# A change to a kernel

A Trainium2 kernel in raw Bass. Each change is traced through the code before it is run; then its result is given, and at the end why.

## The inputs

From the reference program:

~~~python
kernel_name = 'mk_adaln_attn_ffn_d2_seqx_r8_6e4ce1'
~~~

The reference program's inputs, by name, type and shape:

~~~text
x: float32 [8, 256, 128]
cond_1024: float32 [8, 128]
L0_cond_WQ_w: float32 [128, 1024]
L0_cond_WQ_b: float32 [1024]
L0_cond_WK_w: float32 [128, 1024]
L0_cond_WK_b: float32 [1024]
L0_cond_WV_w: float32 [128, 1024]
L0_cond_WV_b: float32 [1024]
L0_cond_WO_w: float32 [1024, 128]
L0_cond_WO_b: float32 [128]
L0_attn_Wqkv: float32 [128, 3072]
L0_attn_Wout: float32 [1024, 128]
L0_attn_bout: float32 [128]
L0_cond2_W_ir: float32 [128, 128]
L0_cond2_W_iz: float32 [128, 128]
L0_cond2_W_in: float32 [128, 128]
L0_cond2_b_ir: float32 [128]
L0_cond2_b_iz: float32 [128]
L0_cond2_b_in: float32 [128]
L0_cond2_W_hr: float32 [128, 128]
L0_cond2_W_hz: float32 [128, 128]
L0_cond2_W_hn: float32 [128, 128]
L0_cond2_b_hn: float32 [128]
L0_ffn_router_w: float32 [8, 128]
L0_ffn_W1: float32 [8, 128, 512]
L0_ffn_b1: float32 [8, 512]
L0_ffn_W2: float32 [8, 512, 128]
L0_ffn_b2: float32 [8, 128]
L1_cond_W: float32 [128, 256]
L1_cond_b: float32 [128]
L1_cond_alpha: float32 [128]
L1_attn_w_q12: float32 [128, 256]
L1_attn_w_k12: float32 [128, 256]
L1_attn_w_v: float32 [128, 128]
L1_attn_lambda_q1: float32 [128]
L1_attn_lambda_k1: float32 [128]
L1_attn_lambda_q2: float32 [128]
L1_attn_lambda_k2: float32 [128]
L1_cond2_weight: float32 [128, 128]
L1_ffn_gate_w: float32 [8, 128]
L1_ffn_wg: float32 [8, 512, 128]
L1_ffn_wu: float32 [8, 512, 128]
L1_ffn_wd: float32 [8, 128, 512]
~~~

## The kernel

This version passes the check below. Parts that the changes do not touch are left out, as marked.

~~~python
from contextlib import ExitStack
import concourse.bass as bass
from concourse import mybir
F32 = mybir.dt.float32
BF16 = mybir.dt.bfloat16
I32 = mybir.dt.int32
ACT = mybir.ActivationFunctionType
ALU = mybir.AluOpType
AX = mybir.AxisListType
P = 128
B, T, D = 8, 256, 128
TOK = B * T
NBLK = TOK // P
HEADS, HD = 16, 64
INNER = HEADS * HD
NC = INNER // P
# ... lines 17 to 33 left out
    def sb(name, shape, dt=F32):
        return ctx.enter_context(nc.sbuf_tensor(name, shape, dt))
    n.sb = sb
# ... lines 37 to 63 left out
def setup(nc, n, a, wq, wk, wv, wo):
# ... lines 65 to 68 left out
    with ExitStack() as local:
# ... lines 70 to 77 left out
        with nc.Block() as block:
# ... lines 79 to 117 left out
            def _(pe):
                pe.wait_ge(ident_done, 1)
                for _ in range(3):
                    nc.tensor.matmul(turn[1][:, :, :], n.ident[:, :], n.ident[:, :].unsqueeze(1).broadcast_to([P, 4, P]),
# ... lines 122 to 131 left out
def local_attention(nc, n, a, yB, wq, wk, wv, wo, wqkv, wout):
    J = 3
    GB = 2
    W = GB * T
    NG = B // GB
    STEPS = NG * NC
    LAG = NC + 2
    NK = LAG + 2
    R = 32
    HR = HEADS
    SCALE = float(HD) ** -0.5
    with ExitStack() as local:
        def sb(name, shape, dt=F32):
            return local.enter_context(nc.sbuf_tensor(name, shape, dt))
        def ps(name, shape, dt=F32):
            return local.enter_context(nc.psum_tensor(name, shape, dt))
# ... lines 148 to 151 left out
        pick = sb("pick", [2 * 3 * HR, J, NC, 2, HD], BF16)
# ... lines 153 to 160 left out
        qb = [sb(f"qb{i}", [P, W]) for i in range(3)]
        kb = sb("kb", [P, NK, GB, T + 2])
        prod = [sb(f"prod{i}", [P, J, W]) for i in range(2)]
        sc_sb = sb("sc_sb", [P, W])
# ... lines 165 to 169 left out
        probT = sb("probT", [2 * 3 * HR, 2, W], BF16)
        p0T = sb("p0T", [HEADS, W])
        term = [sb(f"term{i}", [P, J, W]) for i in range(2)]
        pair = [sb(f"pair{i}", [P, W]) for i in range(2)]
        pj = [ps(f"pj{i}", [P, W]) for i in range(2)]
        bc = [ps(f"bc{i}", [P, W]) for i in range(2)]
        sc = ps("sc", [P, W])
        y_ps = ps("y_ps", [P, W])
        tok = ps("tok", [P, W])
        tr = ps("tr", [2 * 3 * HR, 2, W], BF16)
# ... lines 180 to 191 left out
        with nc.Block() as block:
            @block.sync
            def _(sp):
                sp.dma_start(wqkv[:, :], a["L0_attn_Wqkv"]).then_inc(n.load_linear, 16)
                sp.dma_start(wout[:, :, :], a["L0_attn_Wout"].rearrange("(c p) d -> p c d", p=P)).then_inc(n.load_linear, 16)
                for i, key in enumerate(("L0_cond2_W_ir", "L0_cond2_W_iz", "L0_cond2_W_in",
                                         "L0_cond2_W_hr", "L0_cond2_W_hz", "L0_cond2_W_hn")):
                    sp.dma_start(n.gru_w[:, i, :], a[key]).then_inc(n.load_later, 16)
                for i, key in enumerate(("L0_cond2_b_hn", "L0_cond2_b_ir", "L0_cond2_b_iz", "L0_cond2_b_in")):
# ... lines 201 to 207 left out
            def _(pool):
                pool.memset(pick[:, :, :, :, :], 0.0).then_inc(const_a, 1)
                done = 1
                for j in range(J):
                    for part in range(3):
                        pool.wait_ge(const_a, done)
                        pool.affine_select(out=pick[:, j, :, :, :], in_=pick[:, j, :, :, :], compare_op=ALU.not_equal,
                                           fill=1.0, base=-HR * part - 3 * HR * (j % 2), pattern=[[-2, NC], [-1, 2], [0, HD]],
# ... lines 216 to 218 left out
            def _(pe):
                nc.tensor.matmul(y_ps[:, :], n.ident[:, :], n.ident[:, :].unsqueeze(1).broadcast_to([P, 4, P]), start=True, stop=True)
                pe.wait_ge(n.load_local, 64)
                for i, w in enumerate((wk, wv)):
# ... lines 223 to 226 left out
                def project(s, i):
                    if s >= STEPS:
                        return
                    g, c = divmod(s, NC)
                    k = 2 * s + i
                    if k >= 2:
                        pe.wait_ge(proj_kept, k - 1)
                    w = (wq, wk)[i]
                    nc.tensor.matmul(pj[k % 2][:, :], w[:, P * c:P * c + P], n.xB[:, W * g:W * g + W],
                                     start=True, stop=True).then_inc(proj_done, 1)
                def turn_wq(half):
                    for i in range(4):
                        c = 4 * half + i
                        mm = nc.tensor.transpose(bc[half][:, P * i:P * i + P], wq[:, P * c:P * c + P], n.ident[:, :])
# ... lines 241 to 254 left out
                def turn_cond_values(half):
                    if half == 0:
                        pe.wait_ge(wav_kept, 1)
                        pe.wait_ge(wq_kept, 2)
                    for i in range(4):
                        b = 4 * half + i
                        mm = nc.tensor.transpose(bc[half][0:HEADS, P * i:P * i + P], wavT[:, b, :], n.ident[:, :])
# ... lines 262 to 268 left out
                def scores(s, j):
                    if s >= STEPS:
                        return
                    g, c = divmod(s, NC)
# ... lines 273 to 310 left out
                def spread_probs(u, j):
                    if not 0 <= u < STEPS:
                        return
                    g, c = divmod(u, NC)
# ... lines 315 to 325 left out
                def project_out(u):
                    if not 0 <= u < STEPS:
                        return
                    g, c = divmod(u, NC)
# ... lines 330 to 344 left out
                project(0, 0)
                project(0, 1)
                turn_wq(0)
                project(1, 0)
                turn_wq(1)
                project(1, 1)
                pe.wait_ge(cond_split, 2)
                pe.wait_ge(const_done, 2)
                for s in range(STEPS + LAG + 1):
                    u = s - LAG
                    project(s + 2, 0)
                    if s % NC == 2 and 1 <= s // NC <= NG:
                        project(s + 2, 1)
# ... lines 358 to 361 left out
                    else:
                        spread_probs(u, 0)
                        project(s + 2, 1)
# ... lines 365 to 376 left out
                    if s % NC == 0 and 1 <= s // NC <= NG:
# ... lines 378 to 384 left out
            def _(act):
# ... lines 386 to 401 left out
                def keep_wq(half):
                    act.wait_ge(wq_turned, half + 1)
                    nc.scalar.activation(wqT[:, 4 * half:4 * half + 4, :].rearrange("p c d -> p (c d)"), bc[half][:, :],
                                         ACT.Copy).then_inc(wq_kept, 1)
                def keep_cond_values(half):
                    act.wait_ge(av_turned, half + 1)
                    nc.scalar.activation(av_wo[:, 4 * half:4 * half + 4, :].rearrange("p b d -> p (b d)"),
                                         bc[half][0:HEADS, :], ACT.Copy).then_inc(av_kept, 1)
# ... lines 410 to 430 left out
                def keep_y(g):
                    act.wait_ge(y_part, NC * (g + 1))
                    nc.scalar.activation(yB[:, W * g:W * g + W], y_ps[:, :], ACT.Identity,
# ... lines 434 to 438 left out
                for s in range(STEPS + LAG + 1):
                    after, at = divmod(s, NC)
                    if at == 0 and 1 <= after <= NG:
                        keep_scores(after - 1)
                    if at == 2 and 1 <= after <= NG:
# ... lines 444 to 449 left out
                    if at == 0 and 1 <= after <= NG:
# ... lines 451 to 454 left out
            def _(dve):
# ... lines 456 to 466 left out
                for h in range(2):
                    last = nc.vector.memset(headsel[HD * h:HD * h + HD, R + h:R + h + 1], 1.0)
                last.then_inc(const_done, 1)
                dve.wait_ge(cond_proj, 2)
                for i, (dst, b0) in enumerate(((akT, bk0), (avT, bv0))):
                    src = pj[i][:, 0:NC * B].rearrange("p (c b) -> p c b", b=B)
                    bias = n.cols[:, b0:b0 + NC].unsqueeze(2).broadcast_to([P, NC, B])
                    nc.vector.tensor_tensor(dst[:, :, :], src, bias, ALU.add).then_inc(cond_kept, 1)
                dve.wait_ge(cond_kept, 2)
                for dst, src, scale in ((akZ, akT, SCALE), (avZ, avT, 1.0)):
                    for h in range(2):
                        at = slice(HD * h, HD * h + HD)
                        last = nc.vector.tensor_scalar(dst[at, :, :, h], src[at, :, :], scale, None, ALU.mult)
                    last.then_inc(cond_split, 1)
                def product(s):
# ... lines 482 to 488 left out
                    q = qb[s % 3][:, :].rearrange("p (b t) -> p b t", b=GB).unsqueeze(1).broadcast_to([P, J, GB, T])
# ... lines 490 to 495 left out
                def keep_cond_keys():
                    dve.wait_ge(gq_done, 1)
                    for dst, src in ((gq[:, :, :], tok[:, 0:P]), (grow[:, :, :], tok[0:1, P:2 * P])):
                        last = nc.vector.tensor_copy(dst[:, :, 0:HR].rearrange("p b (c h) -> p b c h", h=2),
                                                     src.rearrange("p (c b h) -> p b c h", b=B, h=2))
                    last.then_inc(gq_kept, 1)
# ... lines 502 to 509 left out
                def soft_shift(g):
                    dve.wait_ge(soft, 9 * g + 1)
                    flat = tok[:, :].rearrange("p (i j e) -> p i j e", j=J + 1, e=R)[:, :, :, 0:HR]
                    nc.vector.tensor_tensor(s_sh[:, :, :, :], flat, s_max[:, :, :].unsqueeze(2).broadcast_to(wide),
# ... lines 514 to 518 left out
                def soft_reciprocal(g):
                    dve.wait_ge(soft, 9 * g + 3)
                    nc.vector.reciprocal(s_rec[:, :, :], s_sum[:, :, :]).then_inc(soft, 1)
                def soft_scale(g):
# ... lines 523 to 526 left out
                    nc.vector.tensor_tensor(prob[:, :, :, :], s_exp[:, :, 1:J + 1, :],
                                            s_rec[:, :, :].unsqueeze(2).broadcast_to([P, 4, J, HR]), ALU.mult).then_inc(soft, 1)
# ... lines 529 to 561 left out
                for s in range(STEPS + LAG + 1):
                    u = s - LAG
                    after, at = divmod(s, NC)
                    g = after - 1 if 1 <= after <= NG else None
# ... lines 566 to 580 left out
                        part_high(g)
                    if s == 1:
                        keep_cond_products()
                    if s == 2:
                        keep_cond_keys()
                    if s == 3:
                        keep_cond_bias()
                    if g is not None and at == 0:
                        soft_max(g)
                    weighted(u, 2)
                    if split:
                        part_rest(g)
                        part_middle(g)
                    if g is not None and at == 0:
                        soft_shift(g)
                    pair_terms(u)
                    if split:
                        part_last(g)
                        part_low(g)
def linear_attention(nc, n, yB, wqkv, wout):
    SEG = T // P
    EPS = 1e-6
    PIECES = 12
    ELU = 8
    W = P + 2
    GROUPS = ((0, 1, 2), (3, 4, 5), (6, 7))
    NG = len(GROUPS)
    with ExitStack() as local:
        def sb(name, shape, dt=F32):
            return local.enter_context(nc.sbuf_tensor(name, shape, dt))
        def ps(name, shape):
            return local.enter_context(nc.psum_tensor(name, shape, F32))
        def sem(name):
            return local.enter_context(nc.semaphore(name))
        kk = [sb(f"kk{i}", [P, SEG, INNER]) for i in range(2)]
        vv = [sb(f"vv{i}", [P, SEG, NC, 2, HD + 1]) for i in range(2)]
# ... lines 617 to 630 stand in the diff
        elu_done = sem("l_elu"); v_kept = sem("l_v"); kv_done = sem("l_kv"); kv_kept = sem("l_kv_kept")
        att_done = sem("l_att"); rec_step = sem("l_rec"); normed = sem("l_normed")
        turned = sem("l_turned"); turned_kept = sem("l_turned_kept"); out_done = sem("l_out"); added = sem("l_added")
        def kind(i):
            if i >= ELU:
                return "v", i - ELU
            return ("k", "q")[i // 2 % 2], 2 * (i // 4) + i % 2
        def elu_target(b, i):
            what, j = kind(i)
            if what == "k":
                return kk[b % 2][:, j // 2, 512 * (j % 2):512 * (j % 2) + 512]
            return qq[b % 2][:, 2 * j:2 * j + 2, :].rearrange("p c t -> p (c t)")
        bias_high = sb("bias_high", [2 * SPLIT + E, 4, P], BF16)
        bias_rest = sb("bias_rest", [2 * SPLIT + E, 4, P])
        bias_split = sem("bias_split")
        with nc.Block() as block:
            @block.gpsimd
            def _(pool):
                pool.wait_ge(n.load_later, n.later_loads)
                done = 0
                for width, count, at in ((1, 4, 0), (E, 1, 4)):
                    for part in range(3):
                        rows = slice(SPLIT * part, SPLIT * part + width)
                        value = n.gru_b[rows, :, :] if at == 0 else n.b2[rows, :].unsqueeze(1)
                        high, rest = bias_high[rows, 0:count, :], bias_rest[rows, 0:count, :]
                        for _ in range(part):
                            pool.tensor_copy(high, value).then_inc(bias_split, 1)
                            done += 1
                            pool.wait_ge(bias_split, done)
                            pool.tensor_tensor(rest, value, high, ALU.subtract).then_inc(bias_split, 1)
                            done += 1
                            pool.wait_ge(bias_split, done)
                            value = rest
                        pool.tensor_copy(n.bias_parts[rows, at:at + count, :], value).then_inc(bias_split, 1)
                        done += 1
            @block.tensor
            def _(pe):
                pe.wait_ge(n.load_linear, 32)
                def project(b, i):
                    if b >= B:
                        return
                    g = PIECES * b + i
                    if g >= 2:
                        pe.wait_ge(piece_kept, g - 1)
                    what, j = kind(i)
                    if what == "q":
                        for c in range(2):
                            c0 = (2 * j + c) * P
                            mm = nc.tensor.matmul(pj[g % 2][:, T * c:T * c + T], wqkv[:, c0:c0 + P],
                                                  yB[:, T * b:T * b + T], start=True, stop=True)
                    else:
                        at = T * b + P * (j // 2)
                        c0 = INNER * (1 if what == "k" else 2) + 512 * (j % 2)
                        mm = nc.tensor.matmul(pj[g % 2][:, :], yB[:, at:at + P], wqkv[:, c0:c0 + 512],
                                              start=True, stop=True)
                    mm.then_inc(proj_done, 1)
                def key_values(b, j):
                    g = 2 * b + j
                    if g >= 2:
                        pe.wait_ge(kv_kept, g - 1)
                    for k in range(NC // 2):
                        c = NC // 2 * j + k
                        for i in range(SEG):
                            for h in range(2):
                                at = P * c + HD * h
                                mm = nc.tensor.matmul(kv_ps[j][HD * h:HD * h + HD, k, :], kk[b % 2][:, i, at:at + HD],
                                                      vv[b % 2][:, i, c, h, :], start=(i == 0), stop=(i == SEG - 1))
                    mm.then_inc(kv_done, 1)
                def attend(b, j):
                    i, grp = divmod(j, NG)
                    g = 2 * NG * b + j
                    pe.wait_ge(kv_kept, 2 * b + (1, 2, 2)[grp])
# ... lines 703 to 710 stand in the diff
                    pe.wait_ge(normed, 2 * NG * b + NG * i + (2, 3)[half])
                    if 4 * b + j >= 1:
                        pe.wait_ge(turned_kept, 4 * b + j)
                    for k in range(4):
                        c = 4 * half + k
                        mm = nc.tensor.transpose(t_ps[:, k, :], heads[:, i, P * c:P * c + P], n.ident[:, :])
                    mm.then_inc(turned, 1)
                def outputs(b):
                    pe.wait_ge(turned_kept, 4 * (b + 1))
                    if b >= 1:
                        pe.wait_ge(added, b)
                    for c in range(NC):
                        mm = nc.tensor.matmul(out_ps[:, :], wout[:, c, :], headsT[:, c, :], start=(c == 0), stop=(c == NC - 1))
                    mm.then_inc(out_done, 1)
                pe.wait_ge(const, 1)
                for i in range(PIECES):
                    project(0, i)
                for b in range(B):
                    pe.wait_ge(elu_done, ELU * (b + 1))
                    pe.wait_ge(v_kept, 4 * (b + 1))
                    for i in range(2):
# ... lines 732 to 747 stand in the diff
                    turn(b, 3)
                    project(b + 1, 10)
                    project(b + 1, 11)
                    outputs(b)
            @block.scalar
            def _(act):
                act.wait_ge(const, 1)
                def keep(b, i):
                    if b >= B:
                        return
                    g = PIECES * b + i
                    act.wait_ge(proj_done, g + 1)
                    if i >= ELU:
                        j = i - ELU
                        if b >= 2:
                            act.wait_ge(kv_done, 2 * (b - 1))
                        out = vv[b % 2][:, j // 2, 4 * (j % 2):4 * (j % 2) + 4, :, 0:HD]
                        nc.scalar.activation(out, pj[g % 2][:, :].rearrange("p (c h f) -> p c h f", h=2, f=HD), ACT.Copy).then_inc(piece_kept, 1)
                        act.wait_ge(piece_kept, g + 1)
                        act.sem_inc(v_kept, 1)
                        return
                    e = ELU * b + i
                    if e >= 2:
                        act.wait_ge(elu_done, e - 1)
                    nc.scalar.activation(ex[e % 2][:, :], pj[g % 2][:, :], ACT.Exp).then_inc(elu_in, 1)
                    nc.scalar.activation(rl[e % 2][:, :], pj[g % 2][:, :], ACT.Relu).then_inc(elu_in, 1)
                    act.wait_ge(elu_in, 2 * (e + 1))
                    act.sem_inc(piece_kept, 1)
                def keep_turned(b, j):
                    i, half = divmod(j, 2)
                    act.wait_ge(turned, 4 * b + j + 1)
                    if b >= 1 and j == 0:
                        act.wait_ge(out_done, b)
                    nc.scalar.activation(headsT[:, 4 * half:4 * half + 4, P * i:P * i + P], t_ps[:, :, :],
                                         ACT.Copy).then_inc(turned_kept, 1)
                for i in range(PIECES):
                    keep(0, i)
                for b in range(B):
                    for i in range(6):
                        keep(b + 1, i)
                    keep_turned(b, 0)
                    keep(b + 1, 6)
                    keep_turned(b, 1)
                    keep(b + 1, 7)
                    keep(b + 1, 8)
                    keep_turned(b, 2)
                    keep(b + 1, 9)
                    keep_turned(b, 3)
                    keep(b + 1, 10)
                    keep(b + 1, 11)
            @block.vector
            def _(dve):
                for i in range(2):
                    nc.vector.memset(vv[i][:, :, :, :, HD:HD + 1], 1.0)
                nc.vector.memset(kv[:, :, :], 0.0).then_inc(const, 1)
                dve.wait_ge(const, 1)
                def elu(b, e):
                    if b >= B:
                        return
                    g = ELU * b + e
                    dve.wait_ge(elu_in, 2 * (g + 1))
                    if b >= 2 and e == 0:
                        dve.wait_ge(kv_done, 2 * (b - 1))
                    if b >= 2 and e == 2:
                        dve.wait_ge(att_done, 2 * NG * (b - 1))
                    nc.vector.scalar_tensor_tensor(elu_target(b, e), ex[g % 2][:, :], 1.0, rl[g % 2][:, :],
                                                   ALU.min, ALU.add).then_inc(elu_done, 1)
                def keep_key_values(b, j):
                    dve.wait_ge(kv_done, 2 * b + j + 1)
# ... lines 817 to 839 stand in the diff
                    dve.wait_ge(out_done, b + 1)
                    bout = ROWS["bout"][0]
                    x = n.xT[:, :].rearrange("p (t b) -> p b t", b=B)[:, b]
                    nc.vector.scalar_tensor_tensor(x, out_ps[:, :], n.cols[:, bout:bout + 1], n.xB[:, T * b:T * b + T],
                                                   ALU.add, ALU.add).then_inc(added, 1)
                for e in range(ELU):
                    elu(0, e)
                for b in range(B):
                    keep_key_values(b, 0)
                    keep_key_values(b, 1)
                    elu(b + 1, 0)
                    elu(b + 1, 1)
                    for e in range(2, ELU):
                        elu(b + 1, e)
                        normalise(b, e - 2)
                    add(b)
def recurrence(nc, n, a, hist, w1, w2, diffT):
    G = P // B
    GROUPS = T // G
    JOBS = GROUPS * E
    HALVES = 2 * JOBS
    STEPS = HALVES + 4
    FREE = G - 1
    SEG = T // P
    FILL = 5
    BURST = 23
    IN_SCAN = (GROUPS - 1) * (G - 1)
    EARLY, MIDDLE, LATE = 2, 4, 2
    b10, b20, r0 = ROWS["b1"][0], ROWS["b2_0"][0], ROWS["router"][0]
    assert IN_SCAN % 2 == 1
    def expert_step(s):
        return (s // G - 1) * (G - 1) + s % G if s >= G and s % G != FREE else None
    with ExitStack() as local:
        def sb(name, shape, dt=F32):
            return local.enter_context(nc.sbuf_tensor(name, shape, dt))
        def sem(name):
            return local.enter_context(nc.semaphore(name))
        def bank(name, stack=local):
            return stack.enter_context(nc.psum_tensor(name, [P, 512], F32))
        h_bank, y_bank, turn = [bank("gh_ps0")], [bank("gy_ps0")], bank("g_turn")
        slot = [turn[:, P * i:P * i + P] for i in range(4)]
        hid = [sb(f"ghid{i}", [P, NF, P]) for i in range(2)]
        diff, y0 = sb("g_diff", [P, D]), sb("g_y0", [P, D])
        top, mark, first_e, choice = sb("g_top", [P, 1]), sb("g_mark", [P, E]), sb("g_first", [P, 1]), sb("g_choice", [P, P])
        choiceT = sb("g_choiceT", [P, P], BF16)
        iota_m8, zero_hot = sb("g_iota", [P, E]), sb("g_zero_hot", [P, E])
        logits = sb("logits", [P, NBLK, E])
        picks, parts = sb("r_picks", [P, NBLK, P], BF16), sb("r_parts", [P, NBLK, P], BF16)
        h_in = sem("g_h_in"); h_done = sem("g_h_done"); y_in = sem("g_y_in"); summed = sem("g_summed")
        logits_in = sem("g_logits"); choosing = sem("g_choosing"); choice_in = sem("g_choice_in")
        choice_kept = sem("g_choice_kept"); bias_in = sem("g_bias_in"); bias_kept = sem("g_bias_kept"); back_in = sem("g_back_in"); kept = sem("g_kept")
        def second(ap):
            return ap.rearrange("p (b two) -> p two b", two=2)[:, 1]
        def first(ap):
            return ap.rearrange("p (b two) -> p two b", two=2)[:, 0]
# ... lines 895 to 898 left out
        def expert_products(pe, w):
            rings = len(h_bank)
            if w < HALVES:
                v, half = divmod(w, 2)
                grp, e = divmod(v, E)
                if w >= rings:
                    pe.wait_ge(h_done, 2 * (w - rings + 1))
                for f in range(2):
                    c0 = P * (2 * half + f)
                    mm = nc.tensor.matmul(h_bank[w % rings][:, P * f:P * f + P], w1[:, e, c0:c0 + P], tokens(grp), start=True, stop=True)
                mm.then_inc(h_in, 1)
            if 1 <= w <= HALVES:
                v, half = divmod(w - 1, 2)
                e = v % E
                pe.wait_ge(h_done, 2 * w)
                if half == 0 and v >= rings:
                    pe.wait_ge(summed, v - rings + 1)
                for f in (2 * half, 2 * half + 1):
                    mm = nc.tensor.matmul(y_bank[v % rings][:, 0:P], hid[v % 2][:, f, :], w2[:, e, f, :], start=(f == 0), stop=(f == NF - 1))
                if half:
                    mm.then_inc(y_in, 1)
            grp, k = divmod(w, G)
            if k == 0 and grp < GROUPS:
                if grp:
                    pe.wait_ge(bias_kept, grp)
                nc.tensor.matmul(slot[2][:, 0:E], tokens(grp), n.cols[:, r0:r0 + E], start=True, stop=True).then_inc(logits_in, 1)
            if k == 2 and grp < GROUPS:
                pe.wait_ge(choosing, 4 * (grp + 1))
                nc.tensor.transpose(slot[2], choice[:, :], n.ident[:, :]).then_inc(choice_in, 1)
            if k == 2 and grp:
                pe.wait_ge(bias_kept, grp)
                pe.wait_ge(summed, E * grp)
                nc.tensor.transpose(slot[1], diff[:, :], n.ident[:, :])
                nc.tensor.transpose(slot[0], y0[:, :], n.ident[:, :]).then_inc(back_in, 1)
            if k == 5 and grp < GROUPS:
                pe.wait_ge(choice_kept, grp + 1)
                pe.wait_ge(kept, 2 * grp)
                nc.tensor.matmul(slot[2], n.bias_parts[:, 4, :], choiceT[:, :], start=True, stop=True).then_inc(bias_in, 1)
        def expert_relu(act, w):
            if w >= HALVES:
                return
            v, half = divmod(w, 2)
# ... lines 941 to 944 left out
            for f in range(2):
                at = b10 + NF * e + 2 * half + f
                nc.scalar.activation(hid[v % 2][:, 2 * half + f, :], h_bank[w % len(h_bank)][:, P * f:P * f + P], ACT.Relu,
                                     bias=n.cols[:, at:at + 1]).then_inc(h_done, 1)
        def choose(dve, g, k):
# ... lines 950 to 959 left out
            else:
# ... lines 961 to 964 left out
                ins = V.scalar_tensor_tensor(choice[:, 0:3 * SPLIT].rearrange("p (k c) -> p k c", c=SPLIT)[:, :, 0:E],
                                             iota_m8[:, :].unsqueeze(1).broadcast_to(three), first_e[:, 0:1],
                                             zero_hot[:, :].unsqueeze(1).broadcast_to(three), ALU.is_equal, ALU.subtract)
            ins.then_inc(choosing, 1)
        def expert_sums(dve, w):
            V = nc.vector
            grp, k = divmod(w, G)
            if k == 3 and grp:
                cols = slice(P * (grp - 1), P * grp)
                dve.wait_ge(back_in, grp)
                V.scalar_tensor_tensor(n.xT[:, cols], slot[0], n.cols[:, b20:b20 + 1], n.xT[:, cols],
                                       ALU.add, ALU.add).then_inc(kept, 1)
                dve.wait_ge(bias_kept, grp)
                V.tensor_tensor(diffT[:, cols], slot[1], diffT[:, cols], ALU.add).then_inc(kept, 1)
            if k == 4 and grp < GROUPS:
                dve.wait_ge(choice_in, grp + 1)
                V.tensor_copy(choiceT[:, :], slot[2]).then_inc(choice_kept, 1)
            if k == 5 and grp < GROUPS:
                dve.wait_ge(bias_in, grp + 1)
                V.tensor_copy(diffT[:, P * grp:P * grp + P], slot[2]).then_inc(bias_kept, 1)
            v = w // 2 - 1
            if w % 2 == 0 and 0 <= v < JOBS:
                g, e = divmod(v, E)
# ... lines 988 to 998 left out
            if k == 0 and grp < GROUPS:
                choose(dve, grp, 0)
            if k == 1 and grp < GROUPS:
                for i in range(1, 4):
                    choose(dve, grp, i)
        with ExitStack() as scan:
# ... lines 1005 to 1016 left out
            const = ssem("g_const"); r_pre = ssem("r_pre"); z_pre = ssem("z_pre"); n_pre = ssem("n_pre")
# ... lines 1018 to 1023 left out
            with nc.Block() as block:
# ... lines 1025 to 1029 left out
                def _(pool):
# ... lines 1031 to 1033 left out
                    for g in range(GROUPS):
# ... lines 1035 to 1037 left out
                def _(pe):
                    pe.wait_ge(n.load_later, n.later_loads)
                    four = n.identb[:, :].unsqueeze(1).broadcast_to([P, 4, P])
                    for _ in range(BURST):
                        nc.tensor.matmul(y_bank[0][:, :], n.identb[:, :], four, start=True, stop=True)
                    pe.wait_ge(const, 4)
# ... lines 1044 to 1059 left out
                    def block_logits(m):
                        b, half = divmod(m, SEG)
                        pe.wait_ge(turned_b, GROUPS // SEG * (half + 1))
                        return nc.tensor.matmul(slot[3][:, E * m:E * m + E], hB[:, b, P * half:P * half + P],
                                                n.cols[:, r0:r0 + E], start=True, stop=True)
                    inputs(0, -1)
                    for s in range(T):
# ... lines 1067 to 1076 left out
                        if s % G == FREE:
                            if s // G + 1 < GROUPS:
# ... lines 1079 to 1082 left out
                        else:
# ... lines 1084 to 1087 left out
                            grp, k = divmod(w, G)
                            if GROUPS // SEG + 2 <= grp < GROUPS // SEG + 2 + B // 2 and k in (8, 12):
                                pe.wait_ge(bias_kept, grp + 1)
                                block_logits(SEG * (2 * (grp - GROUPS // SEG - 2) + (k == 12)))
# ... lines 1092 to 1096 left out
                def _(act):
                    act.preload_act_table(ACT.Sigmoid)
                    act.wait_ge(const, 4)
# ... lines 1100 to 1110 left out
                def _(dve):
                    V = nc.vector
                    for i in range(2):
                        V.memset(reset[i][:, :], 0.0)
                        V.memset(fresh[i][:, :], 0.0)
                        last = V.memset(mix[i][:, :], 0.0)
                    V.memset(choice[:, :], 0.0)
                    last.then_inc(const, 1)
                    V.tensor_scalar(iota_m8[:, :], n.iota8[:, :], -float(E), None, ALU.add).then_inc(const, 1)
                    V.tensor_scalar(zero_hot[:, :], n.iota8[:, :], 0.0, None, ALU.is_equal).then_inc(const, 1)
                    V.memset(hist[:, 0:16 * (G + 8)], 0.0).then_inc(const, 1)
                    dve.wait_ge(const, 4)
# ... lines 1123 to 1150 left out
        before = sb("before", [P, P])
# ... lines 1152 to 1160 left out
        const = sem("r_const"); step = sem("r_step")
# ... lines 1162 to 1167 left out
        with ExitStack() as early:
            tp = early.enter_context(nc.psum_tensor("tp", [P, TOK], BF16))
            tq = early.enter_context(nc.psum_tensor("tq", [P, TOK], BF16))
            with nc.Block() as block:
                @block.gpsimd
                def _(pool):
                    pool.memset(before[:, :], 1.0).then_inc(const, 1)
                    pool.wait_ge(const, 1)
                    pool.affine_select(out=before[:, :], in_=before[:, :], compare_op=ALU.is_gt, fill=0.0,
                                       base=0, pattern=[[-1, P]], channel_multiplier=1).then_inc(const, 1)
# ... lines 1178 to 1205 left out
                def _(dve):
# ... lines 1207 to 1211 left out
                    def per_token(ap):
                        return ap[:, :].unsqueeze(2).broadcast_to(wide)
# ... lines 1214 to 1217 left out
                    ramp = iota_m8[:, :].unsqueeze(1).broadcast_to(wide)
# ... lines 1219 to 1221 left out
                    done(V.tensor_copy(pick_parts, chosen[:, :, :].unsqueeze(2).broadcast_to([P, NBLK, 3, E])))
                    dve.wait_ge(exp_done, 1)
                    done(V.tensor_reduce(total[:, :], prob[:, :, :], AX.X, ALU.add))
                    done(V.reciprocal(best[:, :], total[:, :]))
# ... lines 1226 to 1239 left out
        pieces = [(i, c0, min(PIECE, TOK - c0), k) for i in range(NBLK) for k, c0 in enumerate(range(P * i, TOK, PIECE))]
        NP = len(pieces)
        w1st = w0 + EARLY + MIDDLE + LATE
        with ExitStack() as middle:
# ... lines 1244 to 1246 left out
            with nc.Block() as block:
                @block.tensor
                def _(pe):
# ... lines 1250 to 1277 left out
                    four = n.identb[:, :].unsqueeze(1).broadcast_to([P, 4, P])
# ... lines 1279 to 1305 left out
                def _(dve):
# ... lines 1307 to 1337 left out
                    for m in range(4):
                        blocks = slice(4 * m, 4 * m + 4)
                        V.tensor_tensor(diag[:, blocks, :], n.identb[:, :].unsqueeze(1).broadcast_to([P, 4, P]),
                                        keep[:, blocks].unsqueeze(2).broadcast_to([P, 4, P]), ALU.mult).then_inc(diag_done, 1)
# ... lines 1342 to 1346 left out
        with nc.Block() as block:
            @block.tensor
            def _(pe):
# ... lines 1350 to 1353 left out
                four = n.identb[:, :].unsqueeze(1).broadcast_to([P, 4, P])
# ... lines 1355 to 1363 left out
            def _(dve):
                V = nc.vector
                for m in range(4):
                    pair = slice(2 * m, 2 * m + 2)
# ... lines 1368 to 1375 left out
def gate_scan(nc, n, a, s2, qk, vt, xt, wb, wgT, wuT, wdT):
    G = 32
# ... lines 1378 to 1391 left out
        at = G * (g - 1) + INPUTS_AT
# ... lines 1393 to 1396 left out
    plan, at = {}, 0
    def put(earliest, items):
        nonlocal at
        at = max(at, earliest)
# ... lines 1401 to 1415 left out
    with ExitStack() as local:
        def sb(name, shape, dt=F32):
            return local.enter_context(nc.sbuf_tensor(name, shape, dt))
# ... lines 1419 to 1438 left out
        turned = sem("s_turned"); w_kept = sem("w_kept"); const = sem("s_const"); z_in = sem("z_in")
# ... lines 1440 to 1445 left out
        with nc.Block() as block:
            @block.sync
            def _(sp):
                sp.sem_clear(n.early_sems)
                for j, (key, dst, e) in enumerate(jobs):
# ... lines 1451 to 1475 left out
            def _(pe):
# ... lines 1477 to 1485 left out
                four = n.identb[:, :].unsqueeze(1).broadcast_to([P, 4, P])
# ... lines 1487 to 1489 left out
                pe.wait_ge(const, 2)
# ... lines 1491 to 1543 left out
            def _(act):
# ... lines 1545 to 1547 left out
                act.wait_ge(const, 2)
                for s in range(T):
# ... lines 1550 to 1554 left out
                    j, k = divmod(s - 5, EVERY)
# ... lines 1556 to 1580 left out
            def _(dve):
# ... lines 1582 to 1584 left out
                nc.vector.tensor_scalar(leak[:, :], n.cols[:, al:al + 1], -1.0, 1.0, ALU.mult, ALU.add).then_inc(const, 1)
                nc.vector.memset(ones_w[:, :], 1.0)
                nc.vector.memset(s2[:, 0:B], 0.0).then_inc(const, 1)
                dve.wait_ge(const, 2)
# ... lines 1589 to 1599 left out
def diff_attention(nc, n, s2, qk, vt, xt, wb, mt, mrow):
    SPAN = 32
    SCALE = float(D) ** -0.25
    EPS, LAMBDA_INIT = 1e-5, 0.8
    SEG = T // P
# ... lines 1605 to 1608 left out
    with ExitStack() as local:
        def sb(name, shape, dt=F32):
            return local.enter_context(nc.sbuf_tensor(name, shape, dt))
        def ps(name):
            return local.enter_context(nc.psum_tensor(name, [P, 512], F32))
# ... lines 1614 to 1617 left out
        sums = sb("d_sums", [P, UNITS, 2])
# ... lines 1619 to 1627 left out
        s_ps = [ps(f"s_ps{i}").rearrange("p (m t) -> p m t", m=2) for i in range(2)]
        t_ps = [ps(f"dt_ps{i}")[:, 0:SEG * P].rearrange("p (s t) -> p s t", s=SEG) for i in range(2)]
        o_ps = [ps(f"o_ps{i}")[:, 0:D] for i in range(2)]
        x_ps, m_ps = ps("dx_ps"), ps("dm_ps")
# ... lines 1632 to 1635 left out
        least_done = sem("d_least"); mean_done = sem("d_mean_done"); unit_done = sem("d_unit"); normed = sem("d_normed")
# ... lines 1637 to 1642 left out
        turns = {key: i for i, (key, _) in enumerate(sorted(turns.items(), key=lambda kv: kv[1]))}
        with nc.Block() as block:
            @block.gpsimd
            def _(pool):
                pool.memset(power[:, :], -0.5)
                for u in range(UNITS):
                    one = slice(u, u + 1)
                    pool.wait_ge(exp_done, 2 * u + 1)
                    pool.tensor_scalar(least[:, one], sums[:, u, 0:1], D * EPS / GAIN ** 2, None, ALU.mult).then_inc(least_done, 1)
# ... lines 1652 to 1659 left out
            def _(pe):
# ... lines 1661 to 1667 left out
                for i, row in enumerate(("lk1", "lk2")):
# ... lines 1669 to 1681 left out
                def scores(u):
                    b, i = divmod(u, SEG)
# ... lines 1684 to 1696 left out
                def attend(u):
                    pe.wait_ge(t_kept, u + 1)
                    if u >= 2:
                        pe.wait_ge(normed, u - 1)
                    else:
                        pe.wait_ge(lam_exp, 1)
                    if u % 4 == 0:
                        pe.wait_ge(x_kept, turns["v", u // 4] + 1)
                    for i in range(SEG):
                        mm = nc.tensor.matmul(o_ps[u % 2], diffT[u % 2][:, i, :], vt[:, u // SEG * SEG + i, :],
                                              start=(i == 0), stop=(i == SEG - 1))
                    mm.then_inc(o_in, 1)
                def turn_x(b):
                    pe.wait_ge(normed, 2 * b + 2)
# ... lines 1711 to 1725 left out
                for u in range(LAST + 1):
# ... lines 1727 to 1730 left out
                    if 1 <= u <= UNITS:
                        attend(u - 1)
# ... lines 1733 to 1739 left out
            def _(act):
                act.preload_act_table(ACT.Exp)
                for g, src in ((0, x_ps), (1, m_ps)):
                    act.wait_ge(qk_in, g + 1)
                    out = qk[:, 2 * g:2 * g + 2, :].rearrange("p k (b t) -> p k t b", b=B)[:, :, T - SPAN:T]
                    for i in range(2):
                        last = nc.scalar.activation(out[:, i], src[:, 256 * i:256 * i + 256].rearrange("p (t b) -> p t b", b=B),
                                                    ACT.Copy, scale=1.0 if g else -SCALE)
                    last.then_inc(qk_kept, 1)
# ... lines 1749 to 1778 left out
            def _(dve):
                V = nc.vector
                for i, row in enumerate(("lq1", "lq2")):
                    r0 = ROWS[row][0]
                    last = V.tensor_copy(lq[:, i, :], n.cols[:, r0:r0 + 1].broadcast_to([P, P]))
                last.then_inc(pre, 1)
# ... lines 1785 to 1794 left out
                def difference(u):
                    p = u % 2
                    dve.wait_ge(exp_done, 2 * (u + 1))
                    V.reciprocal(inv1[p][:, :], sums[:, u, 1:2]).then_inc(inv_done, 1)
# ... lines 1799 to 1808 left out
                def norm(u):
                    dve.wait_ge(unit_done, u + 1)
                    V.scalar_tensor_tensor(xt[:, u, :], o_ps[u % 2], unit[:, u:u + 1], xt[:, u, :],
                                           ALU.mult, ALU.add).then_inc(normed, 1)
# ... lines 1813 to 1845 left out
def sparse_experts(nc, n, xt, mt, mrow, yrow, wgT, wuT, wdT, out):
# ... lines 1847 to 1855 left out
    with ExitStack() as local:
        def sb(name, shape, dt=F32):
            return local.enter_context(nc.sbuf_tensor(name, shape, dt))
        def ps(name, shape, dt=F32):
            return local.enter_context(nc.psum_tensor(name, shape, dt))
# ... lines 1861 to 1863 left out
        val, mark, one, two, both = (sb(k, wide) for k in ("m_val", "m_mark", "m_one", "m_two", "m_both"))
# ... lines 1865 to 1889 left out
        gu = [ps(f"gu{i}", [P, FF]) for i in range(4)]
        t_ps = [ps(f"xt_ps{i}", [P, NF, P]) for i in range(2)]
        bank_a, bank_b = ps("bank_a", [P, 4, P]), ps("bank_b", [P, 4, P])
# ... lines 1893 to 1897 left out
        const = sem("x_const"); step = sem("x_step"); gap_in = sem("x_gap"); exp_done = sem("x_exp")
# ... lines 1899 to 1905 left out
        with nc.Block() as block:
            @block.tensor
            def _(pe):
                pe.wait_ge(const, 2)
# ... lines 1910 to 1926 left out
                def hidden(j):
# ... lines 1928 to 1934 left out
                    for k, wT in enumerate((wgT, wuT)):
# ... lines 1936 to 1967 left out
            def _(act):
# ... lines 1969 to 1971 left out
                act.wait_ge(const, 2)
# ... lines 1973 to 2004 left out
            def _(dve):
# ... lines 2006 to 2012 left out
                def per_token(ap):
                    return ap.unsqueeze(2).broadcast_to(wide)
                done(V.tensor_scalar(iota_m8[:, :], n.iota8[:, :], -float(E), None, ALU.add))
                scores = mt[:, :, D:D + E]
                ramp = iota_m8[:, :].unsqueeze(1).broadcast_to(wide)
# ... lines 2018 to 2035 left out
                dve.wait_ge(const, 2)
# ... lines 2037 to 2044 left out
                done(V.tensor_tensor(over[:, :, :], size[:, :].unsqueeze(2).broadcast_to(by_e),
                                     steps_of[:, :].unsqueeze(1).broadcast_to(by_e), ALU.is_gt))
# ... lines 2047 to 2055 left out
                done(V.tensor_tensor(base[:, :, :], base[:, :, :], shift[:, :].unsqueeze(2).broadcast_to(by_e), ALU.add))
                after()
                done(V.tensor_tensor(place[:, :, :], cum_ps, base[:, :, :], ALU.add))
                for k, hot in enumerate((one, two)):
# ... lines 2060 to 2073 left out
                V.tensor_tensor(in_blk[:, :, :], blk_ramp[:, :].unsqueeze(1).broadcast_to(every),
                                hi_f[:, :].unsqueeze(2).broadcast_to(every), ALU.is_equal).then_inc(blk_done, 1)
                dve.wait_ge(blk_done, 1)
                V.tensor_tensor(load[:, :, 1, :], in_blk[:, :, :], pair_no[:, :].unsqueeze(2).broadcast_to(every),
                                ALU.mult).then_inc(pay_done, 1)
                for c in range(4):
                    eight = [P, 8, P]
                    V.tensor_tensor(in_lane[:, 8 * c:8 * c + 8, :], lane[:, :].unsqueeze(1).broadcast_to(eight),
                                    lo_f[:, 8 * c:8 * c + 8].unsqueeze(2).broadcast_to(eight), ALU.is_equal).then_inc(lane_done, 1)
                cover = [1, COLS, E]
                done(V.tensor_tensor(passed[:, :, :], blk_ramp[0:1, :].unsqueeze(2).broadcast_to(cover),
                                     edge[0:1, :].unsqueeze(1).broadcast_to(cover), ALU.is_ge))
# ... lines 2086 to 2106 left out
                done(V.reciprocal(p_top[:, :], p_sum[:, :]))
# ... lines 2108 to 2126 left out
                for g in range(4):
                    dve.wait_ge(y_back[g], 32)
                    for k, (y, p) in enumerate(((y0, p_top), (y1, p_next))):
# ... lines 2130 to 2135 left out
            def _(pool):
                pool.memset(tri[:, :], 1.0).then_inc(const, 1)
                pool.wait_ge(const, 1)
# ... lines 2139 to 2148 left out
                pool.iota(dump[:, :], pattern=[[P, COLS]], base=K * TOK, channel_multiplier=1, **ok).then_inc(const, 1)
# ... lines 2150 to 2227 left out
~~~

## The check

Each version is built for the chip and then run in the instruction-level simulator with its race detector on. The run must end, and the outputs must be finite and agree with the reference within bounds. A version can fail by a data race, a semaphore race, a deadlock, NaN or inf, wrong values, a read of memory that it has not written, or a refusal by the build. The simulator fills memory that was never written with NaN and refuses most reads of bytes that still belong to an earlier tile.

## Change 1, to the kernel above

~~~diff
--- before.py
+++ after.py
@@ -617,14 +617,14 @@
         qq = [sb(f"qq{i}", [P, NC, T]) for i in range(2)]
         ex = [sb(f"ex{i}", [P, 512]) for i in range(2)]
         rl = [sb(f"rl{i}", [P, 512]) for i in range(2)]
-        kv = sb("kv", [P, NC, W])
+        kv = sb("kv", [P, NC, HD + 1])
         den = [sb(f"den{i}", [P, 3, 2]) for i in range(2)]
         rec = [sb(f"rec{i}", [P, 3, 2]) for i in range(2)]
         heads = sb("l_heads", [P, SEG, INNER])
         headsT = sb("l_headsT", [P, NC, T])
         pj = [ps(f"lpj{i}", [P, 512]) for i in range(2)]
         kv_ps = [ps(f"kv_ps{i}", [P, NC // 2, HD + 1]) for i in range(2)]
-        att_ps = [ps(f"att_ps{i}", [P, 3, W]) for i in range(2)]
+        att_ps = [ps(f"att_ps{i}", [P, 3, 2, HD + 1]) for i in range(2)]
         t_ps = ps("lt_ps", [P, 4, P])
         out_ps = ps("out_ps", [P, T])
         const = sem("l_const"); proj_done = sem("l_proj"); piece_kept = sem("l_kept"); elu_in = sem("l_elu_in")
@@ -703,8 +703,10 @@
                     if g >= 2:
                         pe.wait_ge(normed, g - 1)
                     for k, c in enumerate(GROUPS[grp]):
-                        mm = nc.tensor.matmul(att_ps[g % 2][:, k, :], qq[b % 2][:, c, P * i:P * i + P], kv[:, c, :],
-                                              start=True, stop=True)
+                        for h in range(2):
+                            at = slice(HD * h, HD * h + HD)
+                            mm = nc.tensor.matmul(att_ps[g % 2][:, k, h, :], qq[b % 2][at, c, P * i:P * i + P], kv[at, c, :],
+                                                  start=True, stop=True)
                     mm.then_inc(att_done, 1)
                 def turn(b, j):
                     i, half = divmod(j, 2)
@@ -732,16 +734,19 @@
                         key_values(b, i)
                     for i in range(NG):
                         project(b + 1, i)
-                    for i in range(NG):
-                        attend(b, i)
-                        project(b + 1, NG + i)
+                    attend(b, 0)
+                    attend(b, 1)
+                    project(b + 1, 3)
+                    project(b + 1, 4)
+                    attend(b, 2)
                     attend(b, 3)
+                    project(b + 1, 5)
                     turn(b, 0)
                     project(b + 1, 6)
                     attend(b, 4)
+                    attend(b, 5)
                     turn(b, 1)
                     project(b + 1, 7)
-                    attend(b, 5)
                     project(b + 1, 8)
                     turn(b, 2)
                     project(b + 1, 9)
@@ -817,23 +822,19 @@
                     if b >= 1 and j == 0:
                         dve.wait_ge(att_done, 2 * NG * b)
                     chunks = slice(NC // 2 * j, NC // 2 * (j + 1))
-                    for h in range(2):
-                        at = slice(HD * h, HD * h + HD)
-                        nc.vector.tensor_copy(kv[at, chunks, HD * h:HD * h + HD], kv_ps[j][at, :, 0:HD])
-                        last = nc.vector.tensor_copy(kv[at, chunks, P + h:P + h + 1], kv_ps[j][at, :, HD:HD + 1])
-                    last.then_inc(kv_kept, 1)
+                    nc.vector.tensor_copy(kv[:, chunks, :], kv_ps[j][:, :, :]).then_inc(kv_kept, 1)
                 def normalise(b, j):
                     i, grp = divmod(j, NG)
                     g, k, c = 2 * NG * b + j, len(GROUPS[grp]), GROUPS[grp][0]
                     dve.wait_ge(att_done, g + 1)
                     if b >= 1 and j == 0:
                         dve.wait_ge(turned, 4 * b)
-                    nc.vector.tensor_scalar(den[g % 2][:, 0:k, :], att_ps[g % 2][:, 0:k, P:W], EPS, None, ALU.add).then_inc(rec_step, 1)
+                    nc.vector.tensor_scalar(den[g % 2][:, 0:k, :], att_ps[g % 2][:, 0:k, :, HD], EPS, None, ALU.add).then_inc(rec_step, 1)
                     dve.wait_ge(rec_step, 2 * g + 1)
                     nc.vector.reciprocal(rec[g % 2][:, 0:k, :], den[g % 2][:, 0:k, :]).then_inc(rec_step, 1)
                     dve.wait_ge(rec_step, 2 * g + 2)
                     out = heads[:, i, P * c:P * (c + k)].rearrange("p (c h d) -> p c h d", h=2, d=HD)
-                    nc.vector.tensor_tensor(out, att_ps[g % 2][:, 0:k, 0:P].rearrange("p c (h d) -> p c h d", h=2),
+                    nc.vector.tensor_tensor(out, att_ps[g % 2][:, 0:k, :, 0:HD],
                                             rec[g % 2][:, 0:k, :].unsqueeze(3).broadcast_to([P, k, 2, HD]),
                                             ALU.mult).then_inc(normed, 1)
                 def add(b):
~~~

### Trace

1. The diff, hunk by hunk.
 - `kv` goes from [P, NC, 130] to [P, NC, 65]. `att_ps[i]` goes from [P, 3, 130] to [P, 3, 2, 65], which is still 390 fp32 = 1560 bytes, inside one 2 KiB bank.
 - `attend` replaces one K=128 matmul per chunk with two K=64 matmuls. Their operands start at partitions 0 and 64, and both write `att_ps[g % 2]`.
 - The PE order of `attend` and `project` changes within a batch.
 - `keep_key_values` becomes one copy of `kv_ps[j]` into `kv[:, chunks, :]`, with one `kv_kept` increment.
 - `normalise` reads `[..., HD]` and `[..., 0:HD]` of the 4-D tile.

2. Values in `kv`. `key_values` writes partitions 64h..64h+63 of `kv_ps[j][.., k, :]` for h = 0 and 1, k = 0..3, all 65 columns. The copy therefore reads 128 x 4 x 65 written elements. Previously the memset zeros filled the off-diagonal blocks. Now each matmul contracts only `at`, so no zeros are needed. Head h of chunk c sits at partitions 64h.. of both `qq` and `kv`, so the product for (k, h) equals the old columns 64h..64h+63, and column 64 equals the old column 128+h. The values agree.

3. Shapes. `att_ps[..][:, 0:k, :, HD]` is [P, k, 2] with steps 130 and 65, matching `den[..][:, 0:k, :]`. `[:, 0:k, :, 0:HD]` is [P, k, 2, 64], matching `out` and the broadcast `rec`. Each instruction has one PSUM tensor input and an SBUF output. The copy pairs [P, 4, 65] with [P, 4, 65]. All are fp32 and legal on VectorE.

4. Order on `kv`. For j == 0 and b >= 1, `dve.wait_ge(att_done, 2 * NG * b)` holds the overwrite until all six attends of batch b-1 are complete. The j = 1 copy follows on the same queue, behind that wait. At b = 0, `dve.wait_ge(const, 1)` follows the memset. Readers wait for `2 * b + (1, 2, 2)[grp]`: group 0 uses chunks 0-2, all covered by the first copy, and groups 1 and 2 wait for both. The single increment fires once per j, as `last.then_inc(kv_kept, 1)` did. The removed copies carried no other waits.

5. Can the new PE order deadlock? DVE runs elu(b+1, e) and then normalise(b, e-2) for e = 2..7. At b = 0:
 - attend 0 waits normed >= 0 only in effect (g < 2), and attend 1 likewise.
 - attend 2 waits normed >= 1, which is normalise 0, behind elu(1,2), which needs project(1,2). That was issued earlier.
 - attend 3 waits 2, behind elu(1,3) and project 3, issued.
 - attend 4 waits 3, behind elu(1,4) and project 4, issued.
 - attend 5 waits 4, behind elu(1,5) and project 5, issued before turn 0.

 The moved attends are all supplied.

6. The ACT side at b = 0. project(1,5) has g = 17 and waits piece_kept >= 16, pieces up to (1,3). keep(1,3) needs elu_done >= 10, through elu(1,1), which has no attend in front. turn 0 waits normed >= 2. turn 1 waits normed >= 3 and turned_kept >= 1. keep_turned(0,0) follows keep(1,5), which needs elu(1,3) and so attend 0. project(1,8) waits for keep(1,6), which comes after keep_turned 0 and needs elu(1,4), behind normalise 1. project(1,9) waits keep(1,7), which needs elu(1,5), behind normalise 3... correction: elu(1,5) is behind normalise 2 only, supplied by attend 2. turn 2 waits normed >= 5 and turn 3 waits 6, both after attends 4 and 5. A middle batch b = 3 has the same offsets (attend 5: g = 23, normed >= 22, normalise(3,3)). At b = 7 the projects return and the elus return, which only removes waits. No cycle exists.

7. Reuse of `att_ps`. attend(b,0) at g = 6b waits normed >= 6b-1, covering the previous user g-2. attend(b,1) waits normed >= 6b. So DVE is out of a bank before PE rewrites it, and `att_done` sits on the last matmul, which completes last in program order. No PE/DVE overlap in a bank arises.

8. Flags. Each matmul has `start=True, stop=True`, and no sum is carried between matmuls. Clearing the bank's bits leaves the data of earlier slices in place. Arithmetic is unaffected.

9. How do the two matmuls of one chunk share the bank? Take b = 0, j = 0, k = 0. h = 0 reads `qq[0][0:64, 0, 0:128]` and `kv[0:64, 0, :]`, which is row tile 0. h = 1 reads partitions 64:128, which is row tile 64. Both outputs cover all 128 partitions, at fp32 columns 0..64 and 65..129 of the same bank `att_ps[0]`. The Trainium skill's page on PSUM says different row tiles cannot access the same PSUM bank at the same time, and that software must synchronise them. It measures two such writes into one bank x quadrant as a `PSUM_COLLISION`, at four or more columns per matmul. Here there are 65 columns and all four quadrants.

10. Does program order on PE close this? The skill's TensorE page says matmuls of different row groups run concurrently, starting about 4 ns apart, with only their completions in order. Queue order therefore does not separate the writes. No wait or semaphore stands between the h = 0 and h = 1 matmuls: the loop has only the two `nc.tensor.matmul` calls, and `mm.then_inc(att_done, 1)` comes after the whole group. Disjoint columns do not help, because the conflict is per bank and quadrant. The old K=128 matmul used the full array height and could not meet this. The pattern repeats at h = 1 of chunk k followed by h = 0 of chunk k+1, in all 48 attends.

11. Other same-engine tilings. `key_values` uses K=128 with outputs at partitions 0:64 and 64:128. Those are column tiles on disjoint partitions, which are allowed in one bank. That contrasts with `attend`, whose tiles overlap in quadrants.

12. Weighing. Values, shapes, `kv` ordering and the wait graph hold. The fault met first is in attend(0, 0): two unordered row-tile writes into bank `att_ps[0]`. The remaining doubt is whether the check models collisions within TensorE. If it does not, the numbers come out right and the version passes. The forecast is a PSUM bank conflict between the h = 0 and h = 1 matmuls.

Verdict before the run: it fails with a data race (chance of passing: 38 in 100).

### Result

The version failed with a data race.

~~~text
PsumBankConflict: PSUM bank conflict (core 0): PE WRITE(att_ps0) and the earlier PE WRITE(att_ps0) both use PSUM bank 4, partitions 0-31, and nothing orders them: the earlier instruction is PE instruction #538 and engine PE is only synchronized with PE instructions through #534. PSUM collision: two Tensor Engine matmuls from different row tiles (stationary operands at SBUF partitions 0 and 64, tiling mode 64x128) write the same PSUM bank quadrant (partitions 0-127 and 0-127) without ordering. The PE array runs different row tiles of one tiling mode concurrently; on trn2 this is NRT error 1004 (PSUM_COLLISION) at 4 or more fp32 columns per matmul and silently wrong sums at 1-2 columns.
Prior Instruction I-1838 :  PE Matmult wait:S[l_kv_kept]>=1 out=[dt.float32@att_ps0_set:[[390, 128], [1, 65]]] in=[dt.float32@kv_set:[[520, 64], [1, 65]], dt.float32@qq0_set:[[2048, 64], [1, 128]]] start_tensor_calc=True stop_tensor_calc=True tile_size=(64, 128) tile_position=(0, 0) 
Current Instruction I-1839 :  PE Matmult out=[dt.float32@att_ps0_set+65:[[390, 128], [1, 65]]] in=[dt.float32@kv_set+33280:[[520, 64], [1, 65]], dt.float32@qq0_set+131072:[[2048, 64], [1, 128]]] start_tensor_calc=True stop_tensor_calc=True tile_size=(64, 128) tile_position=(64, 0) 
~~~

## Trying a fix

Steps 9 and 10 found it: I-1838 (#538, row position 0) and I-1839 (row position 64, column 65) are the h = 0 and h = 1 writes into `att_ps0`, bank 4. A repair must give each row tile its own bank; all eight banks are taken, so heads split the existing pair.

~~~diff
--- before.py
+++ after.py
@@ -625,5 +625,5 @@
         pj = [ps(f"lpj{i}", [P, 512]) for i in range(2)]
         kv_ps = [ps(f"kv_ps{i}", [P, NC // 2, HD + 1]) for i in range(2)]
-        att_ps = [ps(f"att_ps{i}", [P, 3, 2, HD + 1]) for i in range(2)]
+        att_ps = ps("att_ps", [P, 2, 4, P])[:, :, :, 0:HD + 1].rearrange("p h k f -> p k h f")
         t_ps = ps("lt_ps", [P, 4, P])
         out_ps = ps("out_ps", [P, T])
@@ -701,10 +701,10 @@
                     g = 2 * NG * b + j
                     pe.wait_ge(kv_kept, 2 * b + (1, 2, 2)[grp])
-                    if g >= 2:
-                        pe.wait_ge(normed, g - 1)
+                    if g >= 1:
+                        pe.wait_ge(normed, g)
                     for k, c in enumerate(GROUPS[grp]):
                         for h in range(2):
                             at = slice(HD * h, HD * h + HD)
-                            mm = nc.tensor.matmul(att_ps[g % 2][:, k, h, :], qq[b % 2][at, c, P * i:P * i + P], kv[at, c, :],
+                            mm = nc.tensor.matmul(att_ps[:, k, h, :], qq[b % 2][at, c, P * i:P * i + P], kv[at, c, :],
                                                   start=True, stop=True)
                     mm.then_inc(att_done, 1)
@@ -830,10 +830,10 @@
                     if b >= 1 and j == 0:
                         dve.wait_ge(turned, 4 * b)
-                    nc.vector.tensor_scalar(den[g % 2][:, 0:k, :], att_ps[g % 2][:, 0:k, :, HD], EPS, None, ALU.add).then_inc(rec_step, 1)
+                    nc.vector.tensor_scalar(den[g % 2][:, 0:k, :], att_ps[:, 0:k, :, HD], EPS, None, ALU.add).then_inc(rec_step, 1)
                     dve.wait_ge(rec_step, 2 * g + 1)
                     nc.vector.reciprocal(rec[g % 2][:, 0:k, :], den[g % 2][:, 0:k, :]).then_inc(rec_step, 1)
                     dve.wait_ge(rec_step, 2 * g + 2)
                     out = heads[:, i, P * c:P * (c + k)].rearrange("p (c h d) -> p c h d", h=2, d=HD)
-                    nc.vector.tensor_tensor(out, att_ps[g % 2][:, 0:k, :, 0:HD],
+                    nc.vector.tensor_tensor(out, att_ps[:, 0:k, :, 0:HD],
                                             rec[g % 2][:, 0:k, :].unsqueeze(3).broadcast_to([P, k, 2, HD]),
                                             ALU.mult).then_inc(normed, 1)
~~~

Each head's stride is 512 fp32, so each bank sees only one row tile, and the total stays eight banks. Both banks are now reused every group, hence the wait for `normed >= g`. That adds deadlock risk: attend j needs normalise j-1, behind elu(b+1, j+1), whose project is already issued for j = 1 to 5. The remaining risks are VectorE reads that span two banks and the permuted view. Chance of passing: 86 in 100.

The patched version passed the check.

The passing run confirms values, shapes, the two-bank VectorE reads and the wait graph with `normed >= g`; the patched version was not run on a chip. The patch cures the fault: the h = 0 and h = 1 matmuls write different banks. Separate banks were not the only possible repair, as the try's "must" says: waits that order the writes of the two row tiles would also meet the rule. It gives up the overlap of group g's matmuls with `normalise` of group g-1, which the two slots allowed. K = 64 matmuls and the narrow `kv` stay. The printed code shows no other place to mend.

## Why change 1 failed

The rule is in the message and in the Trainium skill's page on PSUM: different row tiles of one tiling mode may not write one bank and quadrant at the same time, and software has to order them. Queue order and disjoint columns do not. Before the change, one K=128 matmul per chunk used all rows of the array, so `attend` had no second row tile.

A chip would be harmed too: at 65 columns per matmul that page gives `PSUM_COLLISION`, error 1004. This kernel was not run on one.

The trace in hindsight. The forecast of a bank conflict was right, though the verdict kept 38 in 100 for passing. Steps 9 and 10 decided it. One clause is false, without effect on the forecast: step 10 says that the TensorE page keeps only the completions in order, while that page has the starts in order too, about 4 ns apart; the executions still overlap, so the conclusion stands. Step 6 corrected its own "behind normalise 3" to normalise 2, and that value holds. The first result settles step 12's doubt whether the check models collisions within TensorE. That run stopped in the first attend, so it did not test the wait graph of steps 5 and 6. The patched version ran to the end with the changed PE order and a stricter wait on `normed`, and its outputs agreed, which bears out the values of step 2. The two-slot reuse in step 7 was not tested, since the patch replaced it.

To carry over. When matmuls use different row tiles, as after a full-height matmul is split into matmuls whose operands start at different partitions (here 0 and 64), check that no two row tiles of one tiling mode write the same PSUM bank and 32-partition quadrant unless a wait or an explicit drain separates them; disjoint columns and PE queue order are not enough.
